# A change to a kernel

A Trainium2 kernel in Tile for eight cores. Each change is traced through the code before it is run; then its result is given, and at the end why.

## The inputs

From the reference program:

~~~python
kernel_name = 'mk_xattn_seq_d1_seqx_r4_e1c75d'
_drawn_inputs = setup_float32
def setup_float32(seed: int=0):
    np.random.seed(seed)
    _w = jnp.asarray
    def _rec_inputs():
        import jax
        import jax.numpy as jnp
        _rk = jax.random.key(0)
        x = -0.0002928 + 1 * jax.random.normal(jax.random.fold_in(_rk, 1), (128, 128, 256), jnp.float32)
        _lenS = 128 - jax.random.randint(jax.random.fold_in(_rk, 7), (128,), 0, max(1, 128 // 4) + 1, jnp.int32)
        _lenS2 = 128 - jax.random.randint(jax.random.fold_in(_rk, 8), (128,), 0, max(1, 128 // 4) + 1, jnp.int32)
        _ctx_1024P = jax.random.normal(jax.random.fold_in(_rk, 11), (128, 16, 256), jnp.float32)
        _ctx_1024c = jax.random.dirichlet(jax.random.fold_in(_rk, 511), 0.3 * jnp.ones((16,), jnp.float32), (128, 128))
        _ctx_1024t = jnp.einsum('bsk,bkd->bsd', _ctx_1024c, _ctx_1024P)
        _ctx_1024t = _ctx_1024t * jax.lax.rsqrt(jnp.mean(jnp.square(_ctx_1024t)) + 1e-12) * 0.953939
        ctx_1024 = -1.39393e-06 + 0.999914 * (_ctx_1024t + 0.3 * jax.random.normal(jax.random.fold_in(_rk, 611), (128, 128, 256), jnp.float32))
        return (x, ctx_1024)
    x, ctx_1024 = _rec_inputs()
    def _L0_xattn_setup():
        import jax, jax.numpy as jnp
        import numpy as np
        B, S, H, N_HEAD = (2, 512, 256, 16)
        NEG = float(-2 ** 32 + 1)
        EPS = 1e-08
        key = jax.random.key(0)
        ks = jax.random.split(key, 11)
        sc = 0.02
        return {'queries': jax.random.normal(ks[0], (B, S, H), dtype=jnp.float32), 'keys': jax.random.normal(ks[1], (B, S, H), dtype=jnp.float32), 'values': jax.random.normal(ks[2], (B, S, H), dtype=jnp.float32), 'Wq': jax.random.normal(ks[3], (H, H), dtype=jnp.float32) * sc, 'bq': jax.random.normal(ks[4], (H,), dtype=jnp.float32) * sc, 'Wk': jax.random.normal(ks[5], (H, H), dtype=jnp.float32) * sc, 'bk': jax.random.normal(ks[6], (H,), dtype=jnp.float32) * sc, 'Wv': jax.random.normal(ks[7], (H, H), dtype=jnp.float32) * sc, 'bv': jax.random.normal(ks[8], (H,), dtype=jnp.float32) * sc, 'Wo': jax.random.normal(ks[9], (H, H), dtype=jnp.float32) * sc, 'bo': jax.random.normal(ks[10], (H,), dtype=jnp.float32) * sc}
    _L0_xattn_all = _L0_xattn_setup()
    _L0_xattn_in = {k: v for k, v in _L0_xattn_all.items() if k in ('Wq', 'bq', 'Wk', 'bk', 'Wv', 'bv', 'Wo', 'bo')}
    del _L0_xattn_all
    return {'x': x, 'ctx_1024': ctx_1024, 'L0_xattn_Wq': _L0_xattn_in['Wq'], 'L0_xattn_bq': _L0_xattn_in['bq'], 'L0_xattn_Wk': _L0_xattn_in['Wk'], 'L0_xattn_bk': _L0_xattn_in['bk'], 'L0_xattn_Wv': _L0_xattn_in['Wv'], 'L0_xattn_bv': _L0_xattn_in['bv'], 'L0_xattn_Wo': _L0_xattn_in['Wo'], 'L0_xattn_bo': _L0_xattn_in['bo']}
def setup_float32(seed=0):
    import zlib
    import numpy as np
    out = dict(_drawn_inputs(seed))
    spreads = {}
    factors = {'ctx_1024': 3.093,
     'L0_xattn_Wq': 8.0,
     'L0_xattn_bq': 8.0,
     'L0_xattn_Wk': 8.0,
     'L0_xattn_bk': 49.5,
     'L0_xattn_Wv': 3.049,
     'L0_xattn_bv': 21.733,
     'L0_xattn_bo': 4.191}
    for name, (base, spread) in spreads.items():
        noise = np.random.default_rng([zlib.crc32(name.encode()), seed]).standard_normal(out[name].shape)
        drawn = base * np.exp(spread * noise) if base else spread * noise
        out[name] = jnp.asarray(drawn.astype(out[name].dtype))
    for name, factor in factors.items():
        out[name] = (out[name] * factor).astype(out[name].dtype)
    return out
def setup_inputs():
    return {k: jnp.asarray(v).astype(jnp.bfloat16) for k, v in setup_float32(0).items()}
~~~

## The kernel

This version passes the check below.

~~~python
import contextlib
from concourse import bass, mybir
from concourse.libnrt import (
    PhysicalAddress,
    get_dma_mask_from_physical,
    logical_to_physical_core_id,
)
from concourse.masks import make_identity
F32 = mybir.dt.float32
BF16 = mybir.dt.bfloat16
U32 = mybir.dt.uint32
ACT = mybir.ActivationFunctionType
ALU = mybir.AluOpType
NB = 16
NF = NB * 256 + 2
C0 = 72.0
NEG = -2.0 ** 32
RLO, RHI = 1e-35, 1e34
KS = 2.0 ** -103
PIECES = [(2 * i, 2 * i + 2) for i in range(7)] + [(14, 15), (15, 16)]
def input_shard_spec():
    return {}
def kernel(tc, ins, outs):
    nc = tc.nc
    x, ctx = ins["x"], ins["ctx_1024"]
    out = outs[0]
    with contextlib.ExitStack() as es, contextlib.ExitStack() as fast:
        cst = es.enter_context(tc.sbuf_pool(name="cst", bufs=1))
        big = es.enter_context(tc.sbuf_pool(name="big", bufs=1))
        wk = es.enter_context(tc.sbuf_pool(name="wk", bufs=2))
        wp = es.enter_context(tc.sbuf_pool(name="wp", bufs=8))
        pS = fast.enter_context(tc.psum_pool(name="pS", bufs=2))
        pR = fast.enter_context(tc.psum_pool(name="pR", bufs=2))
        pO = fast.enter_context(tc.psum_pool(name="pO", bufs=2))
        xs = big.tile([128, NB, 256], BF16, name="xs")
        cs = big.tile([128, NB, 256], BF16, name="cs")
        res = big.tile([128, NF], BF16, name="res")
        gat = big.tile([128, 7, NF], BF16, name="gat")
        nc.gpsimd.memset(gat[:, :, NB * 256:NF], 0.0)
        W = {n: cst.tile([128, 2, 256], BF16, name="w" + n) for n in ("Wk", "Wq", "Wv", "Wo")}
        def loadw(eng, n):
            eng.dma_start(out=W[n][:], in_=ins["L0_xattn_" + n].rearrange("(c p) f -> p c f", p=128))
        bcol = cst.tile([128, 3, 2], BF16, name="bcol")
        def loadb(eng, i, n):
            eng.dma_start(out=bcol[:, i, :], in_=ins["L0_xattn_" + n].rearrange("(c p) -> p c", p=128), allow_slow_non_contiguous=True)
        def loadx(rank, b0, b1):
            src = slice(rank * NB + b0, rank * NB + b1)
            nc.sync.dma_start(out=cs[:, b0:b1, :], in_=ctx[src].rearrange("b p f -> p b f"))
            nc.sync.dma_start(out=xs[:, b0:b1, :], in_=x[src].rearrange("b p f -> p b f"))
        bor = cst.tile([1, 257], BF16, name="bor")
        nc.vector.memset(bor[:, 256:257], 0.0)
        nbv = cst.tile([128, 256], BF16, name="nbv")
        for arm in tc.SwitchCoreId([mybir.EngineType.SP, mybir.EngineType.Activation], n=256):
            rank = arm.logical % 8
            loadw(nc.scalar, "Wk")
            loadx(rank, 0, 2)
            loadw(nc.scalar, "Wq")
            loadb(nc.sync, 1, "bk")
            loadb(nc.sync, 0, "bq")
            loadw(nc.scalar, "Wo")
            loadb(nc.scalar, 2, "bv")
            nc.scalar.dma_start(out=bor[:, 0:256], in_=ins["L0_xattn_bo"][None, :])
            loadx(rank, 2, 4)
            loadw(nc.sync, "Wv")
            nc.sync.dma_start(out=nbv[:], in_=ins["L0_xattn_bv"][None, :].broadcast_to([128, 256]))
            for b0 in (4, 8, 12):
                loadx(rank, b0, b0 + 4)
        wo = W["Wo"]
        mbias = cst.tile([128, 1], F32, name="mbias")
        nc.vector.memset(mbias[:], -C0)
        warm = cst.tile([128, 1], F32, name="warm")
        nc.scalar.activation(warm[:], mbias[:], ACT.Exp)
        zero = cst.tile([128, 512], BF16, name="zero")
        nc.vector.memset(zero[:].bitcast(U32), 0)
        ident = cst.tile([128, 128], BF16, name="ident")
        make_identity(nc, ident[:])
        par = cst.tile([128, 2], F32, name="par")
        hm = cst.tile([128, 8, 16], F32, name="hm")
        nc.gpsimd.memset(hm[:], 0.0)
        nc.gpsimd.affine_select(hm[:], hm[:], pattern=[[16, 8], [1, 16]], compare_op=ALU.not_equal, fill=1.0, base=0, channel_multiplier=-1)
        nc.vector.tensor_reduce(par[:], hm[:].rearrange("p (m s) i -> p s m i", s=2), axis=mybir.AxisListType.XY, op=ALU.add)
        Vx = []
        for i in range(3):
            v = cst.tile([128, 2, 16, 17], BF16, name=f"vx{i}")
            nc.gpsimd.memset(v[:, :, :, 16:17], 1.0)
            Vx.append(v)
        half = cst.tile([128, 4], F32, name="half")
        nc.gpsimd.memset(half[:], 0.5)
        one = cst.tile([128, 1], BF16, name="one")
        nc.gpsimd.memset(one[:], KS)
        fl = cst.tile([128, 4], F32, name="fl")
        bad = cst.tile([1, 1], mybir.dt.int32, name="bad")
        e1 = cst.tile([128, 1], BF16, name="e1")
        nc.gpsimd.memset(e1[:], 1.0)
        bqf = cst.tile([128, 2], F32, name="bqf")
        nbk = cst.tile([128, 2], BF16, name="nbk")
        Rall = cst.tile([128, 16, 17], F32, name="Rall")
        bY = cst.tile([128, 257], BF16, name="bY")
        e2 = cst.tile([128, 128], BF16, name="e2")
        nc.gpsimd.memset(bY[:], 0.0)
        nc.gpsimd.memset(e2[:], 0.0)
        nc.gpsimd.memset(e2[0:1], 1.0)
        nc.gpsimd.memset(e2[32:33], 1.0)
        bf = cst.tile([1, 257], F32, name="bf")
        bh = cst.tile([1, 257], F32, name="bh")
        def biasprep():
            pb = pR.tile([128, 512], F32, name="rot")
            for c in range(2):
                nc.tensor.matmul(pb[0:1, 0:256], lhsT=bcol[:, 2, c:c + 1], rhs=wo[:, c, :], start=c == 0, stop=c == 1)
            for c in range(2):
                nc.tensor.matmul(pb[0:1, 256:257], lhsT=bcol[:, 1, c:c + 1], rhs=one[:], start=c == 0, stop=c == 1)
            nc.vector.tensor_tensor(bf[:], pb[0:1, 0:257], bor[:], op=ALU.add)
            nc.vector.tensor_copy(bY[0:1, :], bf[:])
        def biaslow():
            nc.vector.tensor_tensor(bh[:], bf[:], bY[0:1, :], op=ALU.subtract)
            nc.vector.tensor_copy(bY[32:33, :], bh[:])
        T, KT, QT, Qz, P, S, ps, On, OT, po, rrs, mvs, sds, st6s = ({} for _ in range(14))
        def warm_pe(n):
            for i in range(n):
                w = pO.tile([128, 512], F32, name="po")
                nc.tensor.matmul(w[:, 0:256], lhsT=zero[:, 0:128], rhs=zero[:, 0:256], start=True, stop=True)
        def t_first(i, s):
            pt = pR.tile([128, 2, 2, 256], BF16, name="rot")
            for b in range(2):
                for c in range(2):
                    nc.tensor.transpose(pt[:, i, c, b * 128:(b + 1) * 128], s[:, b, c * 128:(c + 1) * 128], ident[:])
            nc.vector.tensor_copy(T[0][:, i].bitcast(U32), pt[:, i].bitcast(U32))
        def t_pe(p):
            ps["T", p] = pt = pR.tile([128, 2, 2, 256], BF16, name="rot")
            for i, s in enumerate((cs, xs)):
                for b in range(2):
                    for c in range(2):
                        nc.tensor.transpose(pt[:, i, c, b * 128:(b + 1) * 128], s[:, 2 * p + b, c * 128:(c + 1) * 128], ident[:])
        def t_copy(p):
            T[p] = t = wk.tile([128, 2, 2, 256], BF16, name="T", bufs=4)
            nc.vector.tensor_copy(t[:].bitcast(U32), ps.pop(("T", p))[:].bitcast(U32))
        def proj(p, i, w):
            ps[w, p] = a = pR.tile([128, 2, 256], F32, name="rot")
            for oc in range(2):
                oo = slice(oc * 128, (oc + 1) * 128)
                for ic in range(2):
                    nc.tensor.matmul(a[:, oc, :], lhsT=W[w][:, ic, oo], rhs=T[p][:, i, ic, :], start=ic == 0, stop=ic == 1)
        def k_pe(p):
            proj(p, 0, "Wk")
        def k_evac(p):
            a = ps.pop(("Wk", p))
            KT[p] = wk.tile([128, 2, 256], BF16, name="KT", bufs=4)
            nc.vector.tensor_tensor(KT[p][:], a[:], nbk[:].rearrange("p (c o) -> p c o", o=1).to_broadcast([128, 2, 256]), op=ALU.max)
        def q_pe(p):
            proj(p, 1, "Wq")
        def q_relu(p):
            a = ps.pop(("Wq", p))
            QT[p] = wk.tile([128, 2, 256], BF16, name="QT")
            for oc in range(2):
                nc.scalar.activation(QT[p][:, oc, :], a[:, oc, :], ACT.Relu, bias=bqf[:, oc:oc + 1])
        def q_z(p):
            Qz[p] = wk.tile([128, 2, 2, 256], BF16, name="Qz", bufs=4)
            for s in range(2):
                nc.vector.tensor_scalar(Qz[p][:, s], QT[p][:], par[:, s:s + 1], None, op0=ALU.mult)
        def v_pe(p):
            ps["Wv", p] = a = pR.tile([128, 2, 256], F32, name="rot")
            for b in range(2):
                tb = slice(b * 128, (b + 1) * 128)
                for ic in range(2):
                    nc.tensor.matmul(a[:, b, :], lhsT=T[p][:, 0, ic, tb], rhs=W["Wv"][:, ic, :], start=ic == 0, stop=ic == 1)
        def v_evac(p):
            a = ps.pop(("Wv", p))
            nb = nbv[:].rearrange("p (h d) -> p h d", d=16)[:, None, :, :].to_broadcast([128, 2, 16, 16])
            nc.vector.tensor_tensor(Vx[p % 3][:, :, :, 0:16], a[:].rearrange("p b (h d) -> p b h d", d=16), nb, op=ALU.max)
        def s_pe(e):
            B, hf = e // 2, e % 2
            p, tb = B // 2, slice((B % 2) * 128, (B % 2 + 1) * 128)
            S[e] = s_ = pS.tile([128, 2, 2, 2, 128], F32, name="st")
            for oc in range(2):
                for jj in range(2):
                    j = hf * 2 + jj
                    pr = slice(32 * j, 32 * j + 32)
                    nc.tensor.matmul(s_[:, jj, oc], lhsT=KT[p][pr, oc, tb], rhs=Qz[p][pr, :, oc, tb], start=True, stop=True)
        def exp(e):
            P[e] = p = wp.tile([128, 2, 2, 2, 128], BF16, name="P")
            nc.scalar.activation(p[:], S.pop(e)[:], ACT.Exp, bias=mbias[:], scale=0.25)
            pm = p[:].rearrange("p j o s q -> p (j o s) q")
            nc.gpsimd.affine_select(pm, pm, pattern=[[0, 8], [1, 128]], compare_op=ALU.is_ge, fill=0.0, base=0, channel_multiplier=-1)
        def pv_pe(B):
            p, b = B // 2, B % 2
            po[B] = o = pO.tile([128, 512], F32, name="po")
            nc.tensor.matmul(o[:, 272:273], lhsT=e2[:], rhs=bY[:, 256:257], start=True, stop=False)
            for c in range(2):
                nc.tensor.matmul(o[:, 272:273], lhsT=KT[p][:, c, b * 128:(b + 1) * 128], rhs=one[:], start=False, stop=c == 1)
            for hf in range(2):
                for oc in range(2):
                    for jj in range(2):
                        for s in range(2):
                            h = oc * 8 + (hf * 2 + jj) * 2 + s
                            nc.tensor.matmul(o[:, h:h + 257:16], lhsT=P[2 * B + hf][:, jj, oc, s, :], rhs=Vx[p % 3][:, b, h, :], start=True, stop=True)
        def o_recip(B):
            nc.vector.reciprocal(Rall[:, B], po[B][:, 256:273])
        def o_norm(B):
            On[B] = wk.tile([128, 16, 16], BF16, name="On")
            nc.vector.tensor_tensor(On[B][:], po[B][:, 0:256].rearrange("p (d h) -> p h d", h=16),
                                    Rall[:, B, 0:16].rearrange("p (h o) -> p h o", o=1).to_broadcast([128, 16, 16]), op=ALU.mult)
        def o_tr(B):
            pt = po[B][:, 288:416].bitcast(BF16).rearrange("p (c q) -> p c q", c=2)
            ob = On[B][:].rearrange("p h d -> p (h d)")
            for c in range(2):
                nc.tensor.transpose(pt[:, c, :], ob[:, c * 128:(c + 1) * 128], ident[:])
        def o_copy(B):
            OT[B] = wk.tile([128, 2, 128], BF16, name="OT")
            nc.scalar.copy(OT[B][:], po[B][:, 288:416].bitcast(BF16).rearrange("p (c q) -> p c q", c=2))
        def y_pe(B):
            nc.tensor.matmul(po[B][:, 0:256], lhsT=e2[:], rhs=bY[:, 0:256], start=True, stop=False)
            for c in range(2):
                nc.tensor.matmul(po[B][:, 0:256], lhsT=OT[B][:, c, :], rhs=wo[:, c, :], start=False, stop=c == 1)
        def resid(B):
            rrs[B] = wk.tile([128, 256], BF16, name="rr", bufs=6)
            nc.vector.scalar_tensor_tensor(rrs[B][:], po.pop(B)[:, 0:256], 0.0, xs[:, B, :], op0=ALU.max, op1=ALU.add)
        def stats(B):
            if B % 2 == 0:
                mvs[B // 2] = wk.tile([128, 2, 2], F32, name="mv", bufs=4)
            st6s[B] = wk.tile([128, 6], F32, name="st6")
            nc.vector.bn_stats(st6s[B][:], rrs[B][:])
        def aggr(B):
            nc.vector.bn_aggr(mvs[B // 2][:, B % 2, :], st6s[B][:])
        def pow_(p, b0=0, b1=2):
            if b0 == 0:
                sds[p] = wk.tile([128, 2], F32, name="sd")
            nc.gpsimd.tensor_tensor(sds[p][:, b0:b1], mvs[p][:, b0:b1, 1], half[:, b0:b1], op=ALU.pow)
        def sd_eps(p, b0=0, b1=2):
            sd = sds[p]
            nc.vector.tensor_scalar(sd[:, b0:b1], sd[:, b0:b1], (256.0 / 255.0) ** 0.5, 1e-8, op0=ALU.mult, op1=ALU.add)
        def sd_inv(p, b0=0, b1=2):
            nc.vector.reciprocal(sds[p][:, b0:b1], sds[p][:, b0:b1])
        def norm(p, b0=0, b1=2):
            for b in range(b0, b1):
                nc.vector.tensor_scalar(res[:, (2 * p + b) * 256:(2 * p + b + 1) * 256], rrs[2 * p + b][:], mvs[p][:, b, 0:1], sds[p][:, b:b + 1], op0=ALU.subtract, op1=ALU.mult)
        def piece(end):
            for pi, (b0, b1) in enumerate(PIECES):
                if b1 == end:
                    send(tc, cc, pi, b0, b1, gat, res, out)
        def do(f, i, n, *more):
            if 0 <= i < n:
                f(i, *more)
        ENG = mybir.EngineType
        with (tc.collective(replica_groups=[list(range(8))], shared_outs=[gat[:]], sems=len(PIECES)) as cc,
              tc.manual_schedule(engines={ENG.PE, ENG.Activation, ENG.DVE, ENG.Pool})):
            T[0] = wk.tile([128, 2, 2, 256], BF16, name="T", bufs=4)
            warm_pe(8)
            t_first(0, cs)
            warm_pe(2)
            t_first(1, xs)
            warm_pe(1)
            nc.vector.tensor_scalar(nbk[:], bcol[:, 1, :], -1.0, None, op0=ALU.mult)
            nc.vector.tensor_copy(bqf[:], bcol[:, 0, :])
            k_pe(0)
            q_pe(0)
            q_relu(0)
            k_evac(0)
            biasprep()
            warm_pe(4)
            q_z(0)
            biaslow()
            s_pe(0)
            s_pe(1)
            nc.vector.tensor_scalar(nbv[:], nbv[:], -1.0, None, op0=ALU.mult)
            exp(0)
            t_pe(1)
            t_copy(1)
            k_pe(1)
            k_evac(1)
            exp(1)
            s_pe(2)
            q_pe(1)
            exp(2)
            q_relu(1)
            v_pe(0)
            v_evac(0)
            s_pe(3)
            q_z(1)
            exp(3)
            t_pe(2)
            t_copy(2)
            s_pe(4)
            v_pe(1)
            v_evac(1)
            pv_pe(0)
            k_pe(2)
            k_evac(2)
            q_pe(2)
            last = 7
            for p in range(1, 8):
                e = 4 * p
                do(exp, e, 32)
                do(q_relu, p + 1, 8)
                do(s_pe, e + 1, 32)
                do(t_pe, p + 2, 8)
                do(sd_eps, p - 3, last)
                do(o_recip, 2 * p - 2, 16)
                do(sd_inv, p - 3, last)
                do(o_norm, 2 * p - 2, 16)
                do(stats, 2 * p - 4, 16)
                do(o_tr, 2 * p - 2, 16)
                do(norm, p - 3, last)
                do(aggr, 2 * p - 4, 16)
                do(y_pe, 2 * p - 3, 16)
                do(exp, e + 1, 32)
                do(o_copy, 2 * p - 2, 16)
                do(s_pe, e + 2, 32)
                do(t_copy, p + 2, 8)
                do(v_pe, p + 1, 8)
                do(pv_pe, 2 * p - 1, 16)
                do(q_z, p + 1, 8)
                do(resid, 2 * p - 3, 16)
                do(v_evac, p + 1, 8)
                if 0 <= p - 3 < last:
                    piece(2 * p - 4)
                do(exp, e + 2, 32)
                do(s_pe, e + 3, 32)
                do(k_pe, p + 2, 8)
                do(o_recip, 2 * p - 1, 16)
                do(stats, 2 * p - 3, 16)
                do(o_norm, 2 * p - 1, 16)
                do(aggr, 2 * p - 3, 16)
                do(y_pe, 2 * p - 2, 16)
                do(o_tr, 2 * p - 1, 16)
                if p < 7:
                    do(pow_, p - 2, last)
                do(exp, e + 3, 32)
                do(o_copy, 2 * p - 1, 16)
                do(s_pe, e + 4, 32)
                do(q_pe, p + 2, 8)
                if p == 7:
                    y_pe(13)
                    pow_(5)
                do(pv_pe, 2 * p, 16)
                do(k_evac, p + 2, 8)
                do(resid, 2 * p - 2, 16)
            resid(13)
            o_recip(14)
            sd_eps(5)
            o_norm(14)
            sd_inv(5)
            o_tr(14)
            o_copy(14)
            norm(5)
            piece(12)
            stats(12)
            stats(13)
            aggr(12)
            aggr(13)
            pow_(6)
            pv_pe(15)
            y_pe(14)
            resid(14)
            o_recip(15)
            sd_eps(6)
            o_norm(15)
            sd_inv(6)
            o_tr(15)
            o_copy(15)
            norm(6)
            piece(14)
            stats(14)
            aggr(14)
            pow_(7, 0, 1)
            nc.vector.tensor_reduce(fl[:, 0:1], Rall[:], axis=mybir.AxisListType.XY, op=ALU.min)
            y_pe(15)
            resid(15)
            sd_eps(7, 0, 1)
            stats(15)
            sd_inv(7, 0, 1)
            aggr(15)
            pow_(7, 1, 2)
            norm(7, 0, 1)
            piece(15)
            nc.vector.tensor_reduce(fl[:, 1:2], Rall[:], axis=mybir.AxisListType.XY, op=ALU.max)
            sd_eps(7, 1, 2)
            sd_inv(7, 1, 2)
            nc.vector.tensor_scalar(fl[:, 0:1], fl[:, 0:1], RLO, None, op0=ALU.is_ge)
            norm(7, 1, 2)
            nc.vector.scalar_tensor_tensor(fl[:, 2:3], fl[:, 1:2], RHI, fl[:, 0:1], op0=ALU.is_le, op1=ALU.mult)
            nc.vector.tensor_scalar(res[:, NB * 256:NF], fl[:, 2:3].to_broadcast([128, 2]), -1.0, 1.0, op0=ALU.mult, op1=ALU.add)
            piece(16)
            pf = pR.tile([128, 2, 256], F32, name="rot")
            nc.tensor.matmul(pf[0:1, 0, 0:1], lhsT=e1[:], rhs=res[:, NB * 256:NB * 256 + 1], start=True, stop=True)
            nc.tensor.matmul(pf[0:1, 0, 1:8], lhsT=e1[:], rhs=gat[:, :, NB * 256], start=True, stop=True)
            nc.vector.tensor_reduce(fl[0:1, 3:4], pf[0:1, 0, 0:8], axis=mybir.AxisListType.X, op=ALU.add)
            nc.vector.tensor_copy(bad[:], fl[0:1, 3:4])
        fast.close()
        with tc.If(nc.values_load(bad[:], min_val=0, max_val=1024) != 0):
            exact(tc, ins, out, W, ident, hm, bcol, nbv, bor)
def send(tc, cc, pi, b0, b1, gat, res, out):
    nc = tc.nc
    total = 3 * 16 + 4 * 8
    ov = out.rearrange("(r b) p f -> r p b f", b=NB)
    sl = slice(b0 * 256, NF if b1 == NB else b1 * 256)
    for arm in tc.SwitchCoreId([mybir.EngineType.Pool, mybir.EngineType.SP], n=256):
        rank = arm.logical % 8
        if rank == 0:
            nc.sync.dma_start(out=ov[0][:, b0:b1, :], in_=res[:, b0 * 256:b1 * 256].rearrange("p (b f) -> p b f", f=256))
            if pi == 0:
                cc.wait_entry_barrier(synchronizes=[gat[:, :, sl]])
            cc.wait_inc(cc.sems[pi], total, acquire=[gat[:, :, sl]])
            for b in range(b0, b1):
                nc.sync.dma_start(out=ov[1:8, :, b, :].rearrange("r p f -> p r f"), in_=gat[:, :, b * 256:b * 256 + 256])
        else:
            node = arm.node_id_4
            dst = logical_to_physical_core_id(arm.logical - rank, node & 1, trn_type="TRN2")
            src = int(arm) % 128
            pa = PhysicalAddress.from_phys(dst)
            cc.remote_dma(gat[:, rank - 1, sl], res[:, sl], remote_sem=cc.sems[pi],
                          pid=pa.pnc, routing_id=pa.rid, dma_engine_mask=get_dma_mask_from_physical(src, dst))
def exact(tc, ins, out, W, ident, hm, bcol, nbv, bor):
    nc = tc.nc
    with (tc.sbuf_pool(name="fs", bufs=1) as fs, tc.psum_pool(name="fp", bufs=1) as fp):
        def sb(shape, dt, name):
            return fs.tile(shape, dt, name="f_" + name)
        def psum(shape, dt, name):
            return fp.tile(shape, dt, name="f_" + name)
        h8 = sb([128, 8], F32, "h8")
        nc.vector.tensor_reduce(h8[:], hm[:], axis=mybir.AxisListType.X, op=ALU.add)
        bf = sb([128, 2, 2], F32, "bf")
        nc.vector.tensor_copy(bf[:], bcol[:, 0:2, :])
        one = sb([128, 128], BF16, "one")
        nc.vector.memset(one[:], 1.0)
        half = sb([128, 1], F32, "half")
        nc.vector.memset(half[:], 0.5)
        with tc.For_i(0, 128, 1) as i:
            cx = sb([128, 2, 256], BF16, "cx")
            nc.sync.dma_start(out=cx[:, 0, :], in_=ins["ctx_1024"][bass.ds(i, 1)].rearrange("b p f -> p (b f)"))
            nc.sync.dma_start(out=cx[:, 1, :], in_=ins["x"][bass.ds(i, 1)].rearrange("b p f -> p (b f)"))
            pt = psum([128, 2, 2, 128], BF16, "pt")
            for a in range(2):
                for c in range(2):
                    nc.tensor.transpose(pt[:, a, c, :], cx[:, a, c * 128:(c + 1) * 128], ident[:])
            T = sb([128, 2, 2, 128], BF16, "T")
            nc.vector.tensor_copy(T[:], pt[:])
            KQ = sb([128, 2, 2, 128], BF16, "KQ")
            pq = psum([128, 2, 2, 128], F32, "pq")
            for a, w in enumerate(("Wk", "Wq")):
                for oc in range(2):
                    for ic in range(2):
                        nc.tensor.matmul(pq[:, a, oc, :], lhsT=W[w][:, ic, oc * 128:(oc + 1) * 128], rhs=T[:, a, ic, :], start=ic == 0, stop=ic == 1)
            for a in range(2):
                for oc in range(2):
                    nc.vector.tensor_scalar(KQ[:, a, oc, :], pq[:, a, oc, :], bf[:, 1 - a, oc:oc + 1], 0.0, op0=ALU.add, op1=ALU.max)
            pv = psum([128, 256], F32, "pv")
            for ic in range(2):
                nc.tensor.matmul(pv[:], lhsT=T[:, 0, ic, :], rhs=W["Wv"][:, ic, :], start=ic == 0, stop=ic == 1)
            vf = sb([128, 256], F32, "vf")
            V = sb([128, 256], BF16, "V")
            nc.vector.tensor_tensor(vf[:], pv[:], nbv[:], op=ALU.subtract)
            nc.vector.tensor_scalar(V[:], vf[:], 0.0, None, op0=ALU.max)
            pk = psum([128, 128], F32, "pk")
            for c in range(2):
                nc.tensor.matmul(pk[:], lhsT=one[:], rhs=KQ[:, 0, c, :], start=c == 0, stop=c == 1)
            keep = sb([128, 128], F32, "keep")
            drop = sb([128, 128], F32, "drop")
            nc.vector.tensor_scalar(keep[:], pk[:], 0.0, None, op0=ALU.not_equal)
            nc.vector.tensor_scalar(drop[:], keep[:], -1.0, -NEG, op0=ALU.add, op1=ALU.mult)
            On = sb([128, 256], BF16, "On")
            for h in range(16):
                oc, m = h // 8, h % 8
                Qm = sb([128, 128], BF16, "Qm")
                nc.vector.tensor_scalar(Qm[:], KQ[:, 1, oc, :], h8[:, m:m + 1], None, op0=ALU.mult)
                psc = psum([128, 128], F32, "psc")
                nc.tensor.matmul(psc[:], lhsT=Qm[:], rhs=KQ[:, 0, oc, :], start=True, stop=True)
                t = sb([128, 128], F32, "t")
                nc.vector.scalar_tensor_tensor(t[:], psc[:], 0.25, keep[:], op0=ALU.mult, op1=ALU.mult)
                nc.vector.tensor_tensor(t[:], t[:], drop[:], op=ALU.add)
                nc.gpsimd.affine_select(t[:], t[:], pattern=[[-1, 128]], compare_op=ALU.is_ge, fill=NEG, base=0, channel_multiplier=1)
                mx = sb([128, 2], F32, "mx")
                nc.vector.tensor_reduce(mx[:, 0:1], t[:], axis=mybir.AxisListType.X, op=ALU.max)
                nc.vector.tensor_scalar(t[:], t[:], mx[:, 0:1], None, op0=ALU.subtract)
                p = sb([128, 128], BF16, "p")
                nc.scalar.activation(p[:], t[:], ACT.Exp)
                ppt = psum([128, 128], BF16, "ppt")
                nc.tensor.transpose(ppt[:], p[:], ident[:])
                pT = sb([128, 128], BF16, "pT")
                nc.vector.tensor_copy(pT[:], ppt[:])
                nc.vector.tensor_reduce(mx[:, 0:1], p[:], axis=mybir.AxisListType.X, op=ALU.add)
                nc.vector.reciprocal(mx[:, 1:2], mx[:, 0:1])
                po = psum([128, 16], F32, "po")
                nc.tensor.matmul(po[:], lhsT=pT[:], rhs=V[:, h * 16:h * 16 + 16], start=True, stop=True)
                nc.vector.tensor_scalar(On[:, h * 16:h * 16 + 16], po[:], mx[:, 1:2], None, op0=ALU.mult)
            pot = psum([128, 2, 128], BF16, "pt")
            for c in range(2):
                nc.tensor.transpose(pot[:, c, :], On[:, c * 128:(c + 1) * 128], ident[:])
            OT = sb([128, 2, 128], BF16, "OT")
            nc.vector.tensor_copy(OT[:], pot[:])
            py = psum([128, 256], F32, "pv")
            nc.tensor.matmul(py[:], lhsT=one[0:1, :], rhs=bor[:, 0:256], start=True, stop=False)
            for c in range(2):
                nc.tensor.matmul(py[:], lhsT=OT[:, c, :], rhs=W["Wo"][:, c, :], start=False, stop=c == 1)
            rr = sb([128, 256], F32, "rr")
            nc.vector.scalar_tensor_tensor(rr[:], py[:], 0.0, cx[:, 1, :], op0=ALU.max, op1=ALU.add)
            st6 = sb([128, 6], F32, "st6")
            mv = sb([128, 2], F32, "mv")
            nc.vector.bn_stats(st6[:], rr[:])
            nc.vector.bn_aggr(mv[:], st6[:])
            sd = sb([128, 1], F32, "sd")
            nc.gpsimd.tensor_tensor(sd[:], mv[:, 1:2], half[:], op=ALU.pow)
            nc.vector.tensor_scalar(sd[:], sd[:], (256.0 / 255.0) ** 0.5, 1e-8, op0=ALU.mult, op1=ALU.add)
            nc.vector.reciprocal(sd[:], sd[:])
            y = sb([128, 256], BF16, "y")
            nc.vector.tensor_scalar(y[:], rr[:], mv[:, 0:1], sd[:], op0=ALU.subtract, op1=ALU.mult)
            nc.sync.dma_start(out=out[bass.ds(i, 1)].rearrange("b p f -> p (b f)"), in_=y[:])
~~~

## The check

Each version is built for the chip and then run in the instruction-level simulator with its race detector on. The run must end, and the outputs must be finite and agree with the reference within bounds. A version can fail by a data race, a semaphore race, a deadlock, NaN or inf, wrong values, a read of memory that it has not written, or a refusal by the build. The simulator fills memory that was never written with NaN and refuses most reads of bytes that still belong to an earlier tile. Tile gives a tile its slot at its first write; tiles of one tag take their slots in the order in which the code first writes them, while other ready work may be reordered; a deadlock over slots is found when the kernel is built. The race detector takes semaphore waits and drains, with what follows from them, as order. Queue order serves between TensorE's matmuls and transposes, except in the row-tile case below; on another engine it does not order a compute instruction's write after an earlier compute instruction's read, whatever the distance. It also counts as data races, when nothing orders them, two engines on one PSUM bank and 32-partition quadrant, reads included; two matmuls from different row tiles of one tiling mode into one bank and quadrant; and two Pool instructions in which different Q7 cores both read or both write the same 16 partitions, the cores being counted from each operand's start partition. A wait on an engine's compute instruction covers its earlier compute instructions. Most reads of SBUF or PSUM bytes last written under another tensor's name are refused, padding included.

## Change 1, to the kernel above

~~~diff
--- before.py
+++ after.py
@@ -13,7 +13,7 @@
 ALU = mybir.AluOpType
 NB = 16
 NF = NB * 256 + 2
-C0 = 72.0
+C0 = 76.0
 NEG = -2.0 ** 32
 RLO, RHI = 1e-35, 1e34
 KS = 2.0 ** -103
@@ -47,8 +47,7 @@
             src = slice(rank * NB + b0, rank * NB + b1)
             nc.sync.dma_start(out=cs[:, b0:b1, :], in_=ctx[src].rearrange("b p f -> p b f"))
             nc.sync.dma_start(out=xs[:, b0:b1, :], in_=x[src].rearrange("b p f -> p b f"))
-        bor = cst.tile([1, 257], BF16, name="bor")
-        nc.vector.memset(bor[:, 256:257], 0.0)
+        bor = cst.tile([1, 256], BF16, name="bor")
         nbv = cst.tile([128, 256], BF16, name="nbv")
         for arm in tc.SwitchCoreId([mybir.EngineType.SP, mybir.EngineType.Activation], n=256):
             rank = arm.logical % 8
@@ -59,7 +58,7 @@
             loadb(nc.sync, 0, "bq")
             loadw(nc.scalar, "Wo")
             loadb(nc.scalar, 2, "bv")
-            nc.scalar.dma_start(out=bor[:, 0:256], in_=ins["L0_xattn_bo"][None, :])
+            nc.scalar.dma_start(out=bor[:], in_=ins["L0_xattn_bo"][None, :])
             loadx(rank, 2, 4)
             loadw(nc.sync, "Wv")
             nc.sync.dma_start(out=nbv[:], in_=ins["L0_xattn_bv"][None, :].broadcast_to([128, 256]))
@@ -93,23 +92,21 @@
         e1 = cst.tile([128, 1], BF16, name="e1")
         nc.gpsimd.memset(e1[:], 1.0)
         bqf = cst.tile([128, 2], F32, name="bqf")
-        nbk = cst.tile([128, 2], BF16, name="nbk")
+        bkf = cst.tile([128, 2], F32, name="bkf")
         Rall = cst.tile([128, 16, 17], F32, name="Rall")
-        bY = cst.tile([128, 257], BF16, name="bY")
+        bY = cst.tile([128, 256], BF16, name="bY")
         e2 = cst.tile([128, 128], BF16, name="e2")
         nc.gpsimd.memset(bY[:], 0.0)
         nc.gpsimd.memset(e2[:], 0.0)
         nc.gpsimd.memset(e2[0:1], 1.0)
         nc.gpsimd.memset(e2[32:33], 1.0)
-        bf = cst.tile([1, 257], F32, name="bf")
-        bh = cst.tile([1, 257], F32, name="bh")
+        bf = cst.tile([1, 256], F32, name="bf")
+        bh = cst.tile([1, 256], F32, name="bh")
         def biasprep():
             pb = pR.tile([128, 512], F32, name="rot")
             for c in range(2):
                 nc.tensor.matmul(pb[0:1, 0:256], lhsT=bcol[:, 2, c:c + 1], rhs=wo[:, c, :], start=c == 0, stop=c == 1)
-            for c in range(2):
-                nc.tensor.matmul(pb[0:1, 256:257], lhsT=bcol[:, 1, c:c + 1], rhs=one[:], start=c == 0, stop=c == 1)
-            nc.vector.tensor_tensor(bf[:], pb[0:1, 0:257], bor[:], op=ALU.add)
+            nc.vector.tensor_tensor(bf[:], pb[0:1, 0:256], bor[:], op=ALU.add)
             nc.vector.tensor_copy(bY[0:1, :], bf[:])
         def biaslow():
             nc.vector.tensor_tensor(bh[:], bf[:], bY[0:1, :], op=ALU.subtract)
@@ -134,29 +131,25 @@
         def t_copy(p):
             T[p] = t = wk.tile([128, 2, 2, 256], BF16, name="T", bufs=4)
             nc.vector.tensor_copy(t[:].bitcast(U32), ps.pop(("T", p))[:].bitcast(U32))
-        def proj(p, i, w):
-            ps[w, p] = a = pR.tile([128, 2, 256], F32, name="rot")
-            for oc in range(2):
-                oo = slice(oc * 128, (oc + 1) * 128)
+        def qk_pe(p, oc):
+            ps["QK", p, oc] = a = pR.tile([128, 2, 256], F32, name="rot")
+            oo = slice(oc * 128, (oc + 1) * 128)
+            for i, w in enumerate(("Wk", "Wq")):
                 for ic in range(2):
-                    nc.tensor.matmul(a[:, oc, :], lhsT=W[w][:, ic, oo], rhs=T[p][:, i, ic, :], start=ic == 0, stop=ic == 1)
-        def k_pe(p):
-            proj(p, 0, "Wk")
-        def k_evac(p):
-            a = ps.pop(("Wk", p))
-            KT[p] = wk.tile([128, 2, 256], BF16, name="KT", bufs=4)
-            nc.vector.tensor_tensor(KT[p][:], a[:], nbk[:].rearrange("p (c o) -> p c o", o=1).to_broadcast([128, 2, 256]), op=ALU.max)
-        def q_pe(p):
-            proj(p, 1, "Wq")
-        def q_relu(p):
-            a = ps.pop(("Wq", p))
-            QT[p] = wk.tile([128, 2, 256], BF16, name="QT")
-            for oc in range(2):
-                nc.scalar.activation(QT[p][:, oc, :], a[:, oc, :], ACT.Relu, bias=bqf[:, oc:oc + 1])
-        def q_z(p):
-            Qz[p] = wk.tile([128, 2, 2, 256], BF16, name="Qz", bufs=4)
+                    nc.tensor.matmul(a[:, i, :], lhsT=W[w][:, ic, oo], rhs=T[p][:, i, ic, :], start=ic == 0, stop=ic == 1)
+        def k_evac(p, oc):
+            if oc == 0:
+                KT[p] = wk.tile([128, 2, 256], BF16, name="KT", bufs=4)
+            nc.vector.tensor_scalar(KT[p][:, oc, :], ps["QK", p, oc][:, 0, :], bkf[:, oc:oc + 1], 0.0, op0=ALU.add, op1=ALU.max)
+        def q_relu(p, oc):
+            if oc == 0:
+                QT[p] = wk.tile([128, 2, 256], BF16, name="QT")
+            nc.scalar.activation(QT[p][:, oc, :], ps["QK", p, oc][:, 1, :], ACT.Relu, bias=bqf[:, oc:oc + 1])
+        def q_z(p, oc):
+            if oc == 0:
+                Qz[p] = wk.tile([128, 2, 2, 256], BF16, name="Qz", bufs=4)
             for s in range(2):
-                nc.vector.tensor_scalar(Qz[p][:, s], QT[p][:], par[:, s:s + 1], None, op0=ALU.mult)
+                nc.vector.tensor_scalar(Qz[p][:, s, oc, :], QT[p][:, oc, :], par[:, s:s + 1], None, op0=ALU.mult)
         def v_pe(p):
             ps["Wv", p] = a = pR.tile([128, 2, 256], F32, name="rot")
             for b in range(2):
@@ -184,9 +177,8 @@
         def pv_pe(B):
             p, b = B // 2, B % 2
             po[B] = o = pO.tile([128, 512], F32, name="po")
-            nc.tensor.matmul(o[:, 272:273], lhsT=e2[:], rhs=bY[:, 256:257], start=True, stop=False)
-            for c in range(2):
-                nc.tensor.matmul(o[:, 272:273], lhsT=KT[p][:, c, b * 128:(b + 1) * 128], rhs=one[:], start=False, stop=c == 1)
+            for c in range(2):
+                nc.tensor.matmul(o[:, 272:273], lhsT=KT[p][:, c, b * 128:(b + 1) * 128], rhs=one[:], start=c == 0, stop=c == 1)
             for hf in range(2):
                 for oc in range(2):
                     for jj in range(2):
@@ -204,11 +196,14 @@
             ob = On[B][:].rearrange("p h d -> p (h d)")
             for c in range(2):
                 nc.tensor.transpose(pt[:, c, :], ob[:, c * 128:(c + 1) * 128], ident[:])
+        def o_copy_dve(B):
+            OT[B] = wk.tile([128, 2, 128], BF16, name="OT")
+            nc.vector.tensor_copy(OT[B][:].bitcast(U32).rearrange("p c q -> p (c q)"), po[B][:, 288:416].bitcast(U32))
         def o_copy(B):
             OT[B] = wk.tile([128, 2, 128], BF16, name="OT")
             nc.scalar.copy(OT[B][:], po[B][:, 288:416].bitcast(BF16).rearrange("p (c q) -> p c q", c=2))
         def y_pe(B):
-            nc.tensor.matmul(po[B][:, 0:256], lhsT=e2[:], rhs=bY[:, 0:256], start=True, stop=False)
+            nc.tensor.matmul(po[B][:, 0:256], lhsT=e2[:], rhs=bY[:], start=True, stop=False)
             for c in range(2):
                 nc.tensor.matmul(po[B][:, 0:256], lhsT=OT[B][:, c, :], rhs=wo[:, c, :], start=False, stop=c == 1)
         def resid(B):
@@ -243,142 +238,129 @@
         ENG = mybir.EngineType
         with (tc.collective(replica_groups=[list(range(8))], shared_outs=[gat[:]], sems=len(PIECES)) as cc,
               tc.manual_schedule(engines={ENG.PE, ENG.Activation, ENG.DVE, ENG.Pool})):
+            last = 7
             T[0] = wk.tile([128, 2, 2, 256], BF16, name="T", bufs=4)
             warm_pe(8)
             t_first(0, cs)
             warm_pe(2)
             t_first(1, xs)
             warm_pe(1)
-            nc.vector.tensor_scalar(nbk[:], bcol[:, 1, :], -1.0, None, op0=ALU.mult)
+            nc.vector.tensor_copy(bkf[:], bcol[:, 1, :])
             nc.vector.tensor_copy(bqf[:], bcol[:, 0, :])
-            k_pe(0)
-            q_pe(0)
-            q_relu(0)
-            k_evac(0)
+            for oc in range(2):
+                qk_pe(0, oc)
+                q_relu(0, oc)
+                k_evac(0, oc)
+                q_z(0, oc)
             biasprep()
-            warm_pe(4)
-            q_z(0)
+            t_pe(1)
+            s_pe(0)
+            exp(0)
+            s_pe(1)
+            t_copy(1)
             biaslow()
-            s_pe(0)
-            s_pe(1)
             nc.vector.tensor_scalar(nbv[:], nbv[:], -1.0, None, op0=ALU.mult)
-            exp(0)
-            t_pe(1)
-            t_copy(1)
-            k_pe(1)
-            k_evac(1)
+            qk_pe(1, 0)
+            k_evac(1, 0)
+            q_relu(1, 0)
             exp(1)
-            s_pe(2)
-            q_pe(1)
-            exp(2)
-            q_relu(1)
-            v_pe(0)
-            v_evac(0)
-            s_pe(3)
-            q_z(1)
-            exp(3)
-            t_pe(2)
-            t_copy(2)
-            s_pe(4)
-            v_pe(1)
-            v_evac(1)
-            pv_pe(0)
-            k_pe(2)
-            k_evac(2)
-            q_pe(2)
-            last = 7
-            for p in range(1, 8):
-                e = 4 * p
-                do(exp, e, 32)
-                do(q_relu, p + 1, 8)
-                do(s_pe, e + 1, 32)
-                do(t_pe, p + 2, 8)
-                do(sd_eps, p - 3, last)
-                do(o_recip, 2 * p - 2, 16)
-                do(sd_inv, p - 3, last)
-                do(o_norm, 2 * p - 2, 16)
-                do(stats, 2 * p - 4, 16)
-                do(o_tr, 2 * p - 2, 16)
-                do(norm, p - 3, last)
-                do(aggr, 2 * p - 4, 16)
-                do(y_pe, 2 * p - 3, 16)
-                do(exp, e + 1, 32)
-                do(o_copy, 2 * p - 2, 16)
-                do(s_pe, e + 2, 32)
-                do(t_copy, p + 2, 8)
-                do(v_pe, p + 1, 8)
-                do(pv_pe, 2 * p - 1, 16)
-                do(q_z, p + 1, 8)
-                do(resid, 2 * p - 3, 16)
-                do(v_evac, p + 1, 8)
-                if 0 <= p - 3 < last:
-                    piece(2 * p - 4)
-                do(exp, e + 2, 32)
-                do(s_pe, e + 3, 32)
-                do(k_pe, p + 2, 8)
-                do(o_recip, 2 * p - 1, 16)
-                do(stats, 2 * p - 3, 16)
-                do(o_norm, 2 * p - 1, 16)
-                do(aggr, 2 * p - 3, 16)
-                do(y_pe, 2 * p - 2, 16)
-                do(o_tr, 2 * p - 1, 16)
-                if p < 7:
-                    do(pow_, p - 2, last)
-                do(exp, e + 3, 32)
-                do(o_copy, 2 * p - 1, 16)
-                do(s_pe, e + 4, 32)
-                do(q_pe, p + 2, 8)
-                if p == 7:
-                    y_pe(13)
-                    pow_(5)
-                do(pv_pe, 2 * p, 16)
-                do(k_evac, p + 2, 8)
-                do(resid, 2 * p - 2, 16)
+            qk_pe(1, 1)
+            q_z(1, 0)
+            k_evac(1, 1)
+            for B in range(15):
+                m = B // 2
+                e = 2 * B + 2
+                do(o_copy, B - 2, 13)
+                if B == 0:
+                    q_relu(1, 1)
+                if B >= 1:
+                    do(q_relu, (B - 1) // 2 + 2, 8, (B - 1) % 2)
+                s_pe(e)
+                exp(e)
+                s_pe(e + 1)
+                exp(e + 1)
+                do(o_recip, B - 1, 16)
+                do(o_norm, B - 1, 16)
+                if B == 0:
+                    q_z(1, 1)
+                if B >= 1:
+                    do(q_z, (B - 1) // 2 + 2, 8, (B - 1) % 2)
+                if B == 0:
+                    t_pe(2)
+                    t_copy(2)
+                    v_pe(0)
+                    v_evac(0)
+                    pv_pe(0)
+                    qk_pe(2, 0)
+                    k_evac(2, 0)
+                    continue
+                do(qk_pe, m + 2, 8, B % 2)
+                do(o_tr, B - 1, 16)
+                do(k_evac, m + 2, 8, B % 2)
+                do(y_pe, B - 2, 16)
+                if B % 2 == 0:
+                    do(sd_eps, m - 2, last)
+                    do(sd_inv, m - 2, last)
+                    do(norm, m - 2, last)
+                    do(t_pe, m + 3, 8)
+                else:
+                    if B == 1:
+                        t_pe(3)
+                        t_copy(3)
+                    do(v_pe, m + 1, 8)
+                do(resid, B - 2, 16)
+                pv_pe(B)
+                if B % 2 == 0:
+                    if 0 <= m - 2:
+                        piece(2 * m - 2)
+                    do(t_copy, m + 3, 8)
+                else:
+                    do(v_evac, m + 1, 8)
+                do(stats, B - 2, 16)
+                do(aggr, B - 2, 16)
+                if B % 2 == 1:
+                    do(pow_, m - 1, last)
+            o_copy_dve(13)
+            y_pe(13)
+            o_recip(14)
+            o_norm(14)
             resid(13)
-            o_recip(14)
-            sd_eps(5)
-            o_norm(14)
-            sd_inv(5)
             o_tr(14)
-            o_copy(14)
-            norm(5)
-            piece(12)
-            stats(12)
+            o_copy_dve(14)
             stats(13)
-            aggr(12)
             aggr(13)
             pow_(6)
-            pv_pe(15)
             y_pe(14)
             resid(14)
-            o_recip(15)
+            stats(14)
+            aggr(14)
             sd_eps(6)
-            o_norm(15)
             sd_inv(6)
-            o_tr(15)
-            o_copy(15)
             norm(6)
             piece(14)
-            stats(14)
-            aggr(14)
+            pv_pe(15)
+            o_recip(15)
+            o_norm(15)
+            o_tr(15)
+            o_copy_dve(15)
             pow_(7, 0, 1)
             nc.vector.tensor_reduce(fl[:, 0:1], Rall[:], axis=mybir.AxisListType.XY, op=ALU.min)
+            sd_eps(7, 0, 1)
+            sd_inv(7, 0, 1)
+            norm(7, 0, 1)
+            piece(15)
             y_pe(15)
+            nc.vector.tensor_reduce(fl[:, 1:2], Rall[:], axis=mybir.AxisListType.XY, op=ALU.max)
+            nc.vector.tensor_scalar(fl[:, 0:1], fl[:, 0:1], RLO, None, op0=ALU.is_ge)
+            nc.vector.scalar_tensor_tensor(fl[:, 2:3], fl[:, 1:2], RHI, fl[:, 0:1], op0=ALU.is_le, op1=ALU.mult)
+            nc.vector.tensor_scalar(res[:, NB * 256:NF], fl[:, 2:3].to_broadcast([128, 2]), -1.0, 1.0, op0=ALU.mult, op1=ALU.add)
             resid(15)
-            sd_eps(7, 0, 1)
             stats(15)
-            sd_inv(7, 0, 1)
             aggr(15)
             pow_(7, 1, 2)
-            norm(7, 0, 1)
-            piece(15)
-            nc.vector.tensor_reduce(fl[:, 1:2], Rall[:], axis=mybir.AxisListType.XY, op=ALU.max)
             sd_eps(7, 1, 2)
             sd_inv(7, 1, 2)
-            nc.vector.tensor_scalar(fl[:, 0:1], fl[:, 0:1], RLO, None, op0=ALU.is_ge)
             norm(7, 1, 2)
-            nc.vector.scalar_tensor_tensor(fl[:, 2:3], fl[:, 1:2], RHI, fl[:, 0:1], op0=ALU.is_le, op1=ALU.mult)
-            nc.vector.tensor_scalar(res[:, NB * 256:NF], fl[:, 2:3].to_broadcast([128, 2]), -1.0, 1.0, op0=ALU.mult, op1=ALU.add)
             piece(16)
             pf = pR.tile([128, 2, 256], F32, name="rot")
             nc.tensor.matmul(pf[0:1, 0, 0:1], lhsT=e1[:], rhs=res[:, NB * 256:NB * 256 + 1], start=True, stop=True)
~~~

### Trace

1. The diff, hunk by hunk.
- `C0` goes from 72.0 to 76.0, which feeds `mbias`.
- `bor`, `bY`, `bf` and `bh` shrink from 257 to 256 columns, and the memset of `bor[:, 256:257]` goes.
- `nbk` (bf16, negated) becomes `bkf` (F32, not negated).
- `proj`/`k_pe`/`q_pe` become `qk_pe(p, oc)`: one `rot` bank holds K in columns 0:256 and Q in 256:512 for one oc. `k_evac`, `q_relu` and `q_z` take an oc.
- `pv_pe` loses its bias matmul into column 272.
- `o_copy_dve` is new, with tag `OT`.
- The preamble, main loop (now over B = 0..14) and tail are reordered. `warm_pe(4)` goes.

2. Bias tiles. `bor` is now wholly written by its DMA, and `biasprep` adds `pb[0:1, 0:256]` to `bor[:]`, both 256 wide. `bY` is zeroed on Pool, then rows 0 and 32 are written. `y_pe` uses `bY[:]` with N = 256, and `exact` reads `bor[:, 0:256]`. Nothing printed still reads column 256 or `nbk`.

3. Does the K algebra stay right? Before, `max(a, -bk)` equals relu(a+bk) − bk, a shift per query that softmax cancels; column 272 then needed sum(bk)·KS added back. Now `k_evac` gives relu(a+bk) directly, so column 272 is the plain sum, with `start=c == 0`. The two removals match.

4. Range. Scores are now products of non-negative numbers, so score/4 ≥ 0. The smallest row sum is about e^-76 ≈ 9.9e-34, whose reciprocal 1.0e33 is below `RHI` = 1e34. At the top, exp overflows only past score/4 ≈ 164, against about 160 before. Q has spread about 2.6 and K about 8, so scores/4 centre near 13 with spread near 10; the bias shift dropped is a few units. A row past the `RLO` bound would go to `exact`. Column 272 is about 800 · 2^-103 ≈ 8e-29, reciprocal about 1.3e28, in bounds.

5. Operand legality. `k_evac` has one PSUM tensor, an F32 [128,1] scalar, an immediate 0.0, add then max, with bf16 output to SBUF: the form `exact` uses for `KQ`. `q_z` writes `Qz[p][:, s, oc, :]`, which is the layout `s_pe` reads as `Qz[p][pr, :, oc, tb]`. `o_copy_dve` moves [128,128] U32 from PSUM columns 288:416 into `OT` viewed as U32, 128 words each side. It is a same-dtype word copy like `t_copy`.

6. Can ACT and DVE collide on a `rot` bank? `k_evac` reads columns 0:256 and `q_relu` 256:512 of the same 2 KiB bank, which the Trainium skill's PSUM page calls a collision even for two reads. Both reads are of one tile, and Tile serializes any same-bank pair of two engines within a tensor. The order it takes is code order: q_relu first for p = 0, k_evac first elsewhere. This rests on Tile's dependency, and it is the newest kind of access here.

7. `rot` slots, 2 of them, in write order: t0, t0', qk(0,0), qk(0,1), pb, t1, qk(1,0), qk(1,1), then B=0: t2, v0, qk(2,0); B=1: qk(2,1), t3, v1; B=2: qk(3,0), t4; B=3: qk(3,1), v2.
- t2 needs qk(1,0) read: both readers precede it. v0 needs `q_relu(1, 1)`, at the top of B=0.
- t3 needs `q_relu(2, 0)`, at the top of B=1.
- v1 needs qk(2,1) or t3 released, and `q_relu(2, 1)` comes only at B=2, later in code. Is this a cycle?

8. At that point PE stops before `v_pe(1)`. To release qk(2,1), ACT must run exp(4), exp(5), `o_copy(0)`, `q_relu(2, 1)`. These need s_pe(4), s_pe(5), `o_tr(0)` and qk_pe(2,1), all earlier on PE. The bank order also needs `k_evac(2, 1)`, which on DVE follows o_recip(0), o_norm(0) and q_z(2,0), none of which needs v1. So ACT reaches that release, `t_copy(3)` on DVE reaches t3's, and PE resumes with the first of them. The old loop had the same shape, `pv_pe(2p-1)` written ahead of `resid(2p-3)`, and the slot is only taken at the first write. A stall, not a cycle.

9. Steady trips: qk(3,1) needs qk(3,0) or t4 released, by `q_relu(3, 0)` at the top of B=3 or `t_copy(4)` at B=2; qk(4,0) at B=4 needs qk(3,1) or v2 released, by `q_relu(3, 1)` above it or `v_evac(2)` at B=3. At B=10 no `t_pe(8)` is written; qk(7,0) follows v5 and needs qk(6,1) or v5 released, and the q_relu of qk(6,1) is at the top of B=10. v6 at B=11 needs q_relu(7,0), above it; v7 at B=13 needs qk(7,1) or v6 released, by q_relu(7,1) at B=12 or `v_evac(6)` at B=11. For `pf`, every earlier `rot` tile is evacuated. No cycle.

10. `po`: `pv_pe(B)` needs `resid(B-2)`, which stands above it in each trip. `o_tr(B-1)` precedes `o_copy(B-1)` at the next trip, then `y_pe`. In the tail, o_copy_dve(13) follows o_tr(13) of B=14, and `pv_pe(15)` follows resid(13). Each `OT` is filled before its y_pe.

11. Producers before readers. s_pe(4) at B=1 needs KT[1] and Qz[1], finished by q_z(1,1) at B=0; s_pe(8) at B=3 needs q_z(2,1) at B=2. pv_pe(2) needs v_evac(1) at B=1; pv_pe(14) needs v_evac(7) at B=13. Vx[p%3] is rewritten at B = 2p−1, after pv_pe(2p−5). T[4] at B=2 replaces T[0], last read by v_pe(0). KT[p+4] comes at B = 2p+4, after pv_pe(2p+1).

12. Statistics and pieces. pow_(m−1) runs at odd B after aggr(2m−1); norm(m−2) at even B. B=14 gives norm(5) and piece(12), the tail 14, 15, 16, after 2..10 at B=4..12: all nine semaphores in order. mvs[7] is created at stats(14), and its second half is written by aggr(15) before pow_(7,1,2). At most four `rr` tiles are live of six. The reductions over `Rall` follow o_recip(15), so all 16 blocks are written, and the flag columns are set before piece(16).

13. pS pairs: s_pe(e+2) waits on exp(e), always earlier in code. The row tiles j and j+1 still go to separate banks through jj.

14. No fault was found. The riskiest new access is the ACT and DVE pair on a `qk_pe` bank, closed by Tile's same-bank serialization; next is the v1 stall, closed by step 8. The forecast is that the run ends with values as close to the reference as before.

Verdict before the run: it passes the check (chance of passing: 83 in 100).

### Result

The version passed the check.

## Why change 1 passed

A near version read memory that it had not written, or went out of bounds:

~~~text
concourse.bass_interp.WorkerFailure: Worker process crashed during simulation: 1 (exit code 1), 2 (exit code 1), 3 (exit code 1), 4 (exit code 1), 5 (exit code 1), 6 (exit code 1), 7 (exit code 1), 8 (exit code 1)
Worker 1 raised RuntimeError: Attempt to read data for sbuf tensor Qz_5234 (id: 56) accessed memory that's uninitialized
(The other workers' errors are in this exception's `raised`, and on stderr.)
~~~

From that version to this one:

~~~diff
--- before.py
+++ after.py
@@ -274,8 +274,6 @@
                 if B == 0:
                     q_relu(1, 1)
-                if 2 <= B - 1:
+                if B >= 1:
                     do(q_relu, (B - 1) // 2 + 2, 8, (B - 1) % 2)
-                if B == 1:
-                    q_relu(2, 0)
                 s_pe(e)
                 exp(e)
@@ -286,8 +284,6 @@
                 if B == 0:
                     q_z(1, 1)
-                if 2 <= B - 1:
+                if B >= 1:
                     do(q_z, (B - 1) // 2 + 2, 8, (B - 1) % 2)
-                if B == 1:
-                    q_z(2, 0)
                 if B == 0:
                     t_pe(2)
~~~

The split of Q by `oc` is where this could most easily have broken. `s_pe` reads `Qz[p][pr, :, oc, tb]` for both `oc`, so every pair (p, oc) needs its own `q_relu` and `q_z`. For p = 2 to 7, `if B >= 1:` with `do(q_z, (B - 1) // 2 + 2, 8, (B - 1) % 2)` provides them. B = 1 gives (2, 0), B = 2 gives (2, 1), B = 3 gives (3, 0), and B = 12 gives (7, 1). B = 13 and 14 ask for 8, which `do` rejects. Thus `q_z(2, 1)` stands in trip B = 2, before `s_pe(8)` in trip B = 3.

The near version used `if 2 <= B - 1:`, true only from B = 3, plus a special `q_z(2, 0)` at B = 1. Trip B = 2 issued neither `q_relu(2, 1)` nor `q_z(2, 1)`. Half of `Qz[2]` was therefore never written, and `s_pe(8)` with `oc` = 1 is the likely reader behind "sbuf tensor Qz_5234 ... uninitialized"; the message names no instruction. The deciding rule comes from the check and the message: most reads of unwritten bytes are refused, this matmul's read of `Qz` among them.

On a chip. No chip run of this version is shown, and a pass in the simulator leaves that open.

The trace in hindsight. The forecast was right. Step 11 decided it: "s_pe(8) at B=3 needs q_z(2,1) at B=2" is exactly the producer that the near version lacked, and step 9 places the matching `q_relu` calls up to (7, 1) at B = 12. The pass settles, for the check, the doubt of steps 7 and 8: `v_pe(1)` gets its slot without a cycle. It also settles, for the check, step 6's doubt over `k_evac` and `q_relu` reading one `rot` bank.

To carry over. When a change splits a producer into halves and spreads them over loop trips, list every (tile, half) pair that the guard and index formulas emit, first trips included, and match each pair to its first reader.
